# A change to a kernel

A Trainium2 kernel in raw Bass. Each change is traced through the code before it is run; then its result is given, and at the end why.

## The inputs

From the reference program:

~~~python
kernel_name = 'mk_early_fusion_d2_tok_img512_r4_e7622a'
~~~

The reference program's inputs, by name, type and shape:

~~~text
x: float32 [16, 3, 96, 96]
txt: float32 [16, 512, 128]
L0_tok_w: float32 [128, 768]
L0_tok_b: float32 [128]
L0_attn_W1: float32 [128, 640]
L0_attn_b1: float32 [640]
L0_attn_W2: float32 [256, 128]
L0_attn_b2: float32 [128]
L0_attn_gamma: float32 [2, 128]
L0_attn_beta: float32 [2, 128]
L0_attn_norm_scale: float32 []
L0_ffn_W_router: float32 [128, 32]
L0_ffn_b_router: float32 [32]
L0_ffn_W_up: float32 [8, 128, 341]
L0_ffn_b_up: float32 [8, 341]
L0_ffn_W_down: float32 [32, 341, 128]
L0_ffn_b_down: float32 [32, 128]
L1_attn_Wqkv: float32 [384, 128]
L1_attn_gamma: float32 [384]
L1_attn_beta: float32 [384]
L1_attn_Wproj: float32 [128, 128]
L1_attn_bproj: float32 [128]
L1_ffn_ln_scale: float32 [128]
L1_ffn_ln_bias: float32 [128]
L1_ffn_shared_in_w: float32 [512, 128]
L1_ffn_shared_out_w: float32 [128, 256]
L1_ffn_shared_out_b: float32 [128]
L1_ffn_expert_in_w: float32 [512, 128]
L1_ffn_expert_out_weight: float32 [8, 128, 256]
L1_ffn_expert_out_bias: float32 [8, 128]
L1_ffn_group_gate_w: float32 [2, 128]
L1_ffn_expert_gate_w: float32 [8, 128]
L1_ffn_group_bias: float32 [2]
L1_ffn_expert_bias: float32 [8]
~~~

## The kernel

This version passes the check below. Parts that the changes do not touch are left out, as marked.

~~~python
import concourse.bass as bass
from concourse import mybir
from contextlib import ExitStack
import numpy as np
F32 = mybir.dt.float32
BF16 = mybir.dt.bfloat16
I32 = mybir.dt.int32
F32R = mybir.dt.float32r
ALU = mybir.AluOpType
ACT = mybir.ActivationFunctionType
AX = mybir.AxisListType
B = 16
P = 128
TEXT = 512
PATCHES = 36
S = TEXT + PATCHES
NT = B * S
# ... lines 18 to 22 left out
NGRP = 4
SEG = NT // NGRP
SEGP = -(-SEG // 32) * 32
TOPK = NT // NE
BLK = 8
CUTS = 4
WIDE = SEG // CUTS
ROUNDS = -(-(TOPK + BLK - 1) // BLK)
PLANES = 2 * NGRP * CUTS
DUMMY = 1 << 20
TRASH = NT
WORTH = 16384
GREATER = 65536
NROWS = NT + 448
ROWW = P + NE
DFF = 341
FT = [(0, 128), (128, 128), (256, DFF - 256)]
HEADS = 8
HD = 16
CT = 3
CH = CT * P
TILES = -(-NT // CH) * CT
# ... lines 45 to 50 stand in the diff
def _columns():
    at = 0
    for name, n in [("tok_b", 1), ("b2", 1), ("gamma", 2), ("beta", 2), ("norm", 1), ("b1_base", 1), ("b1_u", 2),
                    ("router_b", 1), ("bn_gamma", 3), ("bn_beta", 3), ("proj_b", 1), ("ln_scale", 1), ("ln_bias", 1),
                    ("up_b", 8 * 3), ("gate_b", 10)]:
        COLS[name] = (at, n)
        at += n
    return at
NCOLS = _columns()
MTILES = [(0, 128), (128, 128), (256, ROPE - 256)]
LN_TOTALS = {"centred": lambda n: 8 * NGRP, "evacuated": lambda n: 8 * NGRP, "squared": lambda n: 2 * NGRP,
             "var": lambda n: NGRP, "std": lambda n: NGRP * n, "rstd": lambda n: 3 * NGRP * n,
             "bc": lambda n: 4 * NGRP * n, "scaled": lambda n: 4 * NGRP * n, "joined": lambda n: 4 * NGRP * (n - 1), "eps": lambda n: n}
# ... lines 64 to 67 left out
def layernorm(nc, k, H, XN, variants, tag, gain=None):
    sets = NGRP
    with ExitStack() as st:
        sb = lambda n, s, d: st.enter_context(nc.sbuf_tensor(f"{tag}_{n}", s, d))
        ps = lambda n, s: st.enter_context(nc.psum_tensor(f"{tag}_{n}", s, F32))
# ... lines 73 to 80 left out
        centred, evacuated, squared, var_done, std_done, rstd_done, bc_done, scaled, joined, eps_set = (
# ... lines 82 to 90 left out
        def whole(t, i, g):
# ... lines 92 to 94 left out
        def _(pe):
            def center(i, n):
# ... lines 97 to 99 left out
                nc.tensor.matmul(xc_ps[c % 3][:, 0:HALF], k["center"][:], tokens(H, i, n // 2, n % 2),
# ... lines 101 to 154 left out
        def _(pool):
            def square(i, g):
# ... lines 157 to 159 left out
                nc.gpsimd.tensor_tensor(sq[g][:], whole(XN, i, g), whole(XN, i, g), ALU.mult).then_inc(squared, 1)
            def add_to_h(i, g):
                pool.wait_ge(scaled, scaled0 + 4 * nv * i + g + 1)
                nc.gpsimd.tensor_tensor(whole(H, i, g), whole(H, i, g), for_h[g][:], ALU.add).then_inc(joined, 1)
# ... lines 164 to 173 left out
        def _(dve):
            def invert(i):
                for v in range(nv):
# ... lines 177 to 181 left out
                    if gain is not None and v == nv - 1:
                        nc.vector.tensor_scalar(high[:], rstd[v][:], gain, None, ALU.mult).then_inc(rstd_done, 1)
                        dve.wait_ge(rstd_done, n + 2)
                        nc.vector.scalar_tensor_tensor(low[:], rstd[v][:], gain, high[:], ALU.mult, ALU.subtract).then_inc(rstd_done, 1)
                    else:
                        nc.vector.tensor_copy(high[:], rstd[v][:]).then_inc(rstd_done, 1)
                        dve.wait_ge(rstd_done, n + 2)
                        nc.vector.tensor_tensor(low[:], rstd[v][:], high[:], ALU.subtract).then_inc(rstd_done, 1)
            def scale(i):
                for v in range(nv):
                    for g in range(NGRP):
# ... lines 193 to 197 left out
                        if v < nv - 1:
                            dst = for_h[g][:]
                            if i > 0:
                                dve.wait_ge(joined, joined0 + 4 * (i - 1) + g + 1)
# ... lines 202 to 212 left out
def load_inputs(nc, x, k, H):
    with ExitStack() as st:
        sem = lambda n: nc.alloc_semaphore(f"in_{n}")
# ... lines 216 to 267 left out
        def _(dve):
# ... lines 269 to 271 left out
            for part in range(3):
                nc.vector.tensor_copy(bias_part[part][:], bias_rest[:]).then_inc(cut, 1)
                dve.wait_ge(cut, 2 * part + 2)
                if part < 2:
                    nc.vector.tensor_tensor(bias_rest[:], bias_rest[:], bias_part[part][:], ALU.subtract).then_inc(cut, 1)
# ... lines 277 to 286 left out
def gated_attention(nc, k, x, H, HN, moe_d):
    used = []
    with ExitStack() as st:
        sb = lambda n, s, d=F32: st.enter_context(nc.sbuf_tensor(f"ga_{n}", s, d))
        ps = lambda n, s: st.enter_context(nc.psum_tensor(f"ga_{n}", s, F32))
        sem = lambda n: used.append(nc.alloc_semaphore(f"ga_{n}")) or used[-1]
# ... lines 293 to 300 left out
        W1p = [sb(f"W1_{part}", [P, 5 * P], F32R) for part in range(2)]
# ... lines 302 to 311 left out
        zeros = sb("zeros", [P, NROWS // 4])
        zeros_set, filled = sem("zeros_set"), sem("filled")
# ... lines 314 to 321 left out
        met, hs_low, qk_low, w_cut = sem("met"), sem("hs_low"), sem("qk_low"), sem("w_cut")
        tail0, tail = MTILES[2]
# ... lines 324 to 326 left out
        W1, W2 = k["W1"], k["W2"]
# ... lines 328 to 342 left out
        def _(sp):
            sp.dma_start(cos[:], x["cos"]).then_inc(tables_in, 16)
            sp.dma_start(sin[:], x["sin"]).then_inc(tables_in, 16)
            rows_d, y_d, slots_d = moe_d
            sp.wait_ge(zeros_set, 1)
            w = NROWS // 4
            for sums in (y_d[0], y_d[1]):
                yv = sums.rearrange("(p r) d -> p (r d)", p=P)
                for c in range(4):
                    sp.dma_start(yv[:, c * w:(c + 1) * w], zeros[:]).then_inc(filled, 16)
            sp.dma_start(rows_d[NT:NROWS, :].rearrange("(p r) d -> p (r d)", p=64), zeros[0:64, 0:(NROWS - NT) * ROWW // 64]).then_inc(filled, 16)
            sp.dma_start(slots_d, x["empty_slots"]).then_inc(filled, 16)
            sp.wait_ge(filled, 16 * 10)
        @block.tensor
        def _(pe):
# ... lines 358 to 455 left out
            pe.wait_ge(w_cut, 2)
# ... lines 457 to 536 left out
        def _(pool):
            def keep_hn(b, p, first=False):
# ... lines 539 to 541 left out
                nc.gpsimd.tensor_copy(hs_tail[p][0][:, :, 0:tail], halves(batch(HN, b))[:, :, tail0:HALF]).then_inc(hs_ready, 1)
            def make(b, p, n, first=False):
# ... lines 544 to 547 left out
                pool.sem_inc(met, 1)
# ... lines 549 to 582 left out
            with pool.Fori(0, (B - 2) // 2) as i:
# ... lines 584 to 587 left out
        def _(dve):
            def rotate(b, p, g, first=False):
# ... lines 590 to 595 left out
                if g == TAIL_UNIT:
                    low, high = slice(0, GAP), slice(GAP, 2 * GAP)
# ... lines 598 to 605 left out
            def tokens_low(b, p):
                dve.wait_ge(hs_ready, b + 1)
                whole = halves(batch(HN, b))
                nc.vector.tensor_tensor(hs[p][1][:], whole, hs[p][0][:], ALU.subtract)
                nc.vector.tensor_tensor(hs_tail[p][1][:, :, 0:tail], whole[:, :, tail0:HALF], hs_tail[p][0][:, :, 0:tail], ALU.subtract).then_inc(hs_low, 1)
            def low_of(b, p, n):
                dve.wait_ge(qk_ready, 2 * b + n + 1)
                if n == 0:
                    last = nc.vector.tensor_tensor(q_parts[p][1][:], q[:], q_parts[p][0][:], ALU.subtract)
                else:
                    whole = halves(key[:])
                    nc.vector.tensor_tensor(key_parts[p][1][:], whole[:, :, 0:tail0], key_parts[p][0][:], ALU.subtract)
                    last = nc.vector.tensor_tensor(key_tail[p][1][:, :, 0:tail], whole[:, :, tail0:HALF], key_tail[p][0][:, :, 0:tail], ALU.subtract)
# ... lines 619 to 624 left out
            def residual(b):
                dve.wait_ge(w2_ps, b + 1)
                hb = halves(batch(H, b))
                nc.vector.scalar_tensor_tensor(hb, misc[:, :, 0:HALF], col("b2"), hb, ALU.add, ALU.add).then_inc(resid, 1)
            def units(b, p, first=False, final=False):
                for g in range(UNITS):
                    if g < UNITS - 1:
                        rotate(b, p, g + 1, first and g == 0)
                    elif not final:
                        rotate(b + 1, 1 - p, 0)
                    if g == 0 and not final:
                        tokens_low(b + 1, 1 - p)
                    if g == 2 and not first:
                        residual(b - 1)
                    if g in (2, 4):
# ... lines 640 to 656 stand in the diff
            with dve.Fori(0, (B - 2) // 2) as i:
                units(2 * i + 1, 1)
                units(2 * i + 2, 0)
            units(B - 1, 1, final=True)
            residual(B - 1)
    nc.clear_and_free_semaphores(used)
def moe_first(nc, k, x, H, moe_d):
    rows_d, y_d, slots_d = moe_d
    used = []
    with ExitStack() as st:
        sb = lambda n, s, d=F32: st.enter_context(nc.sbuf_tensor(n, s, d))
        gather_idx = sb("slot_tokens", [P, TILES], I32)
        scatter_idx = sb("slot_sums", [P, TILES], I32)
        with ExitStack() as chst:
            XN = chst.enter_context(nc.sbuf_tensor("XN2", [P, NT], F32))
            T = chst.enter_context(nc.sbuf_tensor("probs_by_token", [P, SEGP], F32))
            PR = chst.enter_context(nc.sbuf_tensor("probs_by_expert", [P, SEGP], F32))
            keys = chst.enter_context(nc.sbuf_tensor("prob_keys", [P, SEGP], F32))
            desc = chst.enter_context(nc.sbuf_tensor("token_order", [P, SEGP], F32))
            half_expert = chst.enter_context(nc.sbuf_tensor("half_expert", [P, P], F32))
            router_norm(nc, k, H, XN, T, PR, keys, desc, half_expert)
            choose_tokens(nc, k, x, XN, T, PR, keys, desc, half_expert, rows_d, slots_d, gather_idx, scatter_idx, used)
        run_experts(nc, k, x, gather_idx, scatter_idx, rows_d, y_d)
    add_rows(nc, k, H, y_d)
# ... lines 681 to 684 left out
def router_norm(nc, k, H, XN, T, PR, keys, desc, half_expert):
# ... lines 686 to 688 left out
    with ExitStack() as st:
        sb = lambda n, s, d=F32: st.enter_context(nc.sbuf_tensor(f"ln2_{n}", s, d))
        ps = lambda n, s: st.enter_context(nc.psum_tensor(f"ln2_{n}", s, F32))
# ... lines 692 to 703 left out
        (centred, evacuated, squared, var_done, std_done, rstd_done, bc_done, scaled, eps_set, logits, logits_out, soft,
         shifted, exps, lowered, summed, weighed, cut, numbered) = (k["ln2_sems"][n] for n in LN2_SEMS)
# ... lines 706 to 709 left out
        def whole(t, i, g):
# ... lines 711 to 722 left out
        def _(pe):
            def center(i, n):
# ... lines 725 to 727 left out
                nc.tensor.matmul(xc_ps[c % 2][:, 0:HALF], k["center"][:], tokens(H, i, n // 2, n % 2),
# ... lines 729 to 825 left out
        def _(pool):
            def square(i, g):
# ... lines 828 to 830 left out
                nc.gpsimd.tensor_tensor(sq[g][:], whole(XN, i, g), whole(XN, i, g), ALU.mult).then_inc(squared, 1)
            def lower(i):
                pool.wait_ge(lowered, i + 1)
                nc.gpsimd.tensor_tensor(blocks(i), blocks(i), wide(mx, i), ALU.subtract).then_inc(shifted, 1)
            def weigh(i):
                pool.wait_ge(summed, i + 1)
# ... lines 837 to 850 left out
        def _(dve):
            chain = [0]
            def link(ins):
                chain[0] += 1
                ins.then_inc(soft, 1)
                dve.wait_ge(soft, chain[0])
            def invert(i):
# ... lines 858 to 863 left out
                nc.vector.tensor_tensor(part_low[:], rstd[:], part_high[:], ALU.subtract).then_inc(rstd_done, 1)
# ... lines 865 to 874 left out
            def greatest(i):
                dve.wait_ge(logits_out, 2 * i + 2)
                link(nc.vector.transpose(part(T, i), part(L, i)))
                link(nc.vector.tensor_reduce(at(mx, i), blocks(i), AX.X, ALU.max))
                dve.sem_inc(lowered, 1)
            def total(i):
                dve.wait_ge(exps, i + 1)
                link(nc.vector.tensor_reduce(at(sm, i), blocks(i), AX.X, ALU.add))
                link(nc.vector.reciprocal(at(rs, i), at(sm, i)))
                dve.sem_inc(summed, 1)
# ... lines 885 to 910 left out
            nc.vector.tensor_tensor(blocks(3), blocks(3), wide(mx, 3), ALU.subtract).then_inc(shifted, 1)
# ... lines 912 to 916 left out
def choose_tokens(nc, k, x, XN, T, PR, keys, desc, half_expert, rows_d, slots_d, gather_idx, scatter_idx, used):
    with ExitStack() as st:
        sb = lambda n, s, d=F32: st.enter_context(nc.sbuf_tensor(f"ct_{n}", s, d))
        ps = lambda n, s: st.enter_context(nc.psum_tensor(f"ct_ps_{n}", s, F32))
        sem = lambda n: used.append(nc.alloc_semaphore(f"ct_s_{n}")) or used[-1]
        GROUPS = [(t, min(4, -(-(NT - t * P) // P))) for t in range(0, TILES, 4)]
        RB = 3
        rows = [sb(f"rows{p}", [P, 4, P]) for p in range(RB)]
# ... lines 925 to 944 left out
        high = sb("high", [P, CUTS, BLK])
        tok = sb("tok", [P, CUTS, BLK])
        ids = sb("ids", [P, CUTS, BLK], I32)
        row = sb("row", [P, CUTS], I32)
        open_ = sb("open", [P, 1])
        n_left_f = sb("n_left_f", [1, 1])
        n_left = sb("n_left", [1, 1], I32)
# ... lines 952 to 958 stand in the diff
        (step, counted, summed, probs_out, rounds_known, id_ready, id_sent, lists_in, lists_f,
         turned, extra, met, id_free) = (sem(n) for n in ("step", "counted", "summed", "probs_out", "rounds_known",
                                            "id_ready", "id_sent", "lists_in", "lists_f", "turned", "extra", "met", "id_free"))
        step2, counted2, summed2, left_known = (sem(n) for n in ("step2", "counted2", "summed2", "left_known"))
        T3 = T[:].rearrange("p (j e) -> p j e", e=32)
        group_row = k["group_row"]
        BITS = 30
# ... lines 966 to 980 left out
        def _(dve):
            chain = [0]
            def link(ins):
                chain[0] += 1
                ins.then_inc(step, 1)
                dve.wait_ge(step, chain[0])
            dve.sem_inc(id_free, 1)
            nc.vector.memset(bit[:], 1 << (LOW - 1))
            nc.vector.memset(trial[:], float(1 << (EARLY - 1)) - 0.5)
            def narrow(i, at, step, counted, summed):
# ... lines 991 to 993 left out
                dve.wait_ge(summed, i + 1)
# ... lines 995 to 1002 left out
            for i in range(EARLY):
# ... lines 1004 to 1008 left out
                nc.vector.tensor_tensor(trial[:], raised[:], lost[:], ALU.subtract).then_inc(trial_set, 1)
# ... lines 1010 to 1013 left out
            dve.wait_ge(summed, 1)
            nc.vector.tensor_scalar(open_[:], tot[:, 0:1], float(TOPK), None, ALU.is_gt).then_inc(counted, 1)
            dve.wait_ge(summed, 2)
            link(nc.vector.reduce_max(n_left_f[:], blk_ps[:], AX.X))
            link(nc.vector.tensor_scalar(n_left[:], n_left_f[:], float(BITS - EARLY - 1), 1.0, ALU.mult, ALU.add))
            dve.sem_inc(left_known, 1)
            left = nc.vector.value_load(n_left[0:1, 0:1], min_val=1, max_val=BITS - EARLY)
            with dve.Fori(0, left) as i:
# ... lines 1022 to 1030 left out
            link(nc.vector.scalar_tensor_tensor(n_gt[:], balance[:], float(WIDE), n_ge[:], ALU.add, ALU.subtract))
            link(nc.vector.tensor_tensor(n_eq[:], n_ge[:], n_gt[:], ALU.subtract))
            nc.vector.tensor_reduce(tot_gt[:], n_gt[:], AX.X, ALU.add).then_inc(counted, 1)
            nc.vector.tensor_reduce(tot_eq[:], n_eq[:], AX.X, ALU.add).then_inc(counted, 1)
# ... lines 1035 to 1045 left out
            dve.wait_ge(summed, N1 + 1)
            link(nc.vector.tensor_scalar(room[:], tot[:, 1:2], -1.0, float(TOPK), ALU.mult, ALU.add))
            link(nc.vector.tensor_tensor(room[:], room[:], tot[:, 2:3], ALU.subtract))
# ... lines 1049 to 1051 left out
            nc.vector.tensor_reduce(tot_take[:], take[:], AX.X, ALU.add).then_inc(counted, 1)
# ... lines 1053 to 1057 left out
            dve.wait_ge(summed, N1 + 2)
# ... lines 1059 to 1066 left out
            nc.vector.tensor_reduce(most[:], n_blk[:], AX.X, ALU.max).then_inc(counted, 1)
            nc.vector.tensor_scalar(cut_high[:], skip[:], -1.0, worth, ALU.mult, ALU.add)
            link(nc.vector.tensor_tensor(flat[:], flat[:], skip[:], ALU.subtract))
            link(nc.vector.tensor_tensor(cut_low[:], cut_high[:], take[:], ALU.subtract))
# ... lines 1071 to 1082 left out
            dve.wait_ge(summed, N1 + 3)
            link(nc.vector.reduce_max(n_round_f[:], blk_ps[:], AX.X))
            link(nc.vector.tensor_copy(n_round[:], n_round_f[:]))
            dve.sem_inc(rounds_known, 1)
# ... lines 1087 to 1089 left out
            with dve.Fori(0, steps) as i:
# ... lines 1091 to 1093 left out
                for c in range(CUTS):
                    dve.wait_ge(step, at + c + 1)
                    dve.sem_inc(met_dve, 1)
                    nc.vector.match_replace(V[:, c, :], top[:, c, :], V[:, c, :], -1.0).then_inc(step, 1)
                dve.wait_ge(step, at + CUTS)
                nc.vector.tensor_scalar(high[:], top[:], float(GREATER // 2), float(GREATER), ALU.is_gt, ALU.mult).then_inc(step, 1)
                dve.wait_ge(step, at + 2 * CUTS + 1)
                nc.vector.scalar_tensor_tensor(tok[:], high[:], float(WORTH + 1), top[:], ALU.add, ALU.subtract).then_inc(step, 1)
                dve.wait_ge(id_free, i + 1)
                dve.wait_ge(step, at + 2 * CUTS + 2)
                nc.vector.tensor_copy(row[:], to_row[:, :, bass.ds(i, 1)].rearrange("p c o -> p (c o)")).then_inc(step, 1)
# ... lines 1105 to 1112 stand in the diff
        @block.scalar
        def _(act):
            for i in range(EARLY):
                act.wait_ge(trial_set, i + 1)
                if i > 0:
                    act.wait_ge(trial_summed, i)
                nc.scalar.activation(junk[:], keys[:, ON_DVE:SEGP], ACT.Sign, bias=trial[:], scale=-1.0, accum_out=signs[:]).then_inc(by_act, 1)
            act.wait_ge(thr_known, 1)
# ... lines 1121 to 1124 left out
            for n, (t, count) in enumerate(GROUPS):
# ... lines 1126 to 1128 left out
                q = min(P, NT - t * P)
                nc.scalar.activation(rows[n % RB][0:q, 0:count, :], row_ps[n % 2][0:q, 0:count * P].rearrange("p (t d) -> p t d", t=count),
                                     ACT.Copy).then_inc(row_kept, 1)
        @block.tensor
        def _(pe):
            def total(i, counted, summed):
                pe.wait_ge(counted, i + 1)
                nc.tensor.matmul(tot[:, 0:1], k["same_expert"][:], cnt[:], start=True, stop=True).then_inc(summed, 1)
# ... lines 1137 to 1141 left out
            total(0, counted, summed)
            pe.wait_ge(counted, 2)
            nc.tensor.matmul(blk_ps[:], open_[:], k["ident"][:], start=True, stop=True).then_inc(summed, 1)
            pe.wait_ge(left_known, 1)
            left = nc.tensor.value_load(n_left[0:1, 0:1], min_val=1, max_val=BITS - EARLY)
            with pe.Fori(0, left) as i:
# ... lines 1148 to 1151 left out
            nc.tensor.matmul(tot[:, 2:3], k["earlier_group"][:], tot_eq[:], start=True, stop=True).then_inc(summed, 1)
            pe.wait_ge(counted, N1 + 3)
            nc.tensor.matmul(tot[:, 3:4], k["earlier_group"][:], tot_take[:], start=True, stop=True).then_inc(summed, 1)
            pe.wait_ge(counted, N1 + 4)
            nc.tensor.matmul(blk_ps[:], most[:], k["ident"][:], start=True, stop=True).then_inc(summed, 1)
            for n, (t, count) in enumerate(GROUPS):
                if n >= 2:
                    pe.wait_ge(row_kept, n - 1)
                for m in range(count):
                    q = min(P, NT - (t + m) * P)
# ... lines 1162 to 1168 stand in the diff
            part = SEG - 32 * whole
            for g in range(NGRP):
                q0 = slice(32 * g, 32 * g + 32)
                sp.dma_start(rows_d[g * SEG:g * SEG + 32 * whole, P:ROWW].rearrange("(j t) e -> t j e", t=32),
                             T3[q0, 0:whole, :]).then_inc(probs_out, 16)
                sp.dma_start(rows_d[g * SEG + 32 * whole:(g + 1) * SEG, P:ROWW], T3[32 * g:32 * g + part, whole, :]).then_inc(probs_out, 16)
            for n, (t, count) in enumerate(GROUPS):
                sp.wait_ge(row_kept, n + 1)
                q = min(P, NT - t * P)
                sp.dma_start(rows_d[t * P:t * P + count * q, 0:P].rearrange("(t p) d -> p t d", p=q),
                             rows[n % RB][0:q, 0:count, :]).then_inc(row_stored[n % RB], 16)
            for p in range(RB):
# ... lines 1181 to 1188 stand in the diff
            steps = nc.gpsimd.value_load(n_round[0:1, 0:1], min_val=1, max_val=ROUNDS)
            with pool.Fori(0, steps) as i:
                pool.wait_ge(id_ready, i + 1)
                pool.sem_inc(met, 1)
                for p in range(CUTS):
                    nc.gpsimd.indirect_dma_start(out=slots_d, out_offset=bass.IndirectOffsetOnAxis(ap=row[:, p:p + 1], axis=0),
                                                 in_=ids[:, p, :], in_offset=None, bounds_check=PLANES * LIST_ROWS - 1,
                                                 oob_is_err=False).then_inc(id_sent, 16)
                pool.wait_ge(id_sent, 16 * CUTS * (i + 1))
                pool.sem_inc(id_free, 1)
            pool.sem_inc(extra, 1)
def run_experts(nc, k, x, gather_idx, scatter_idx, rows_d, y_d):
    with ExitStack() as st:
        sb = lambda n, s, d=F32: st.enter_context(nc.sbuf_tensor(f"ex_{n}", s, d))
        ps = lambda n, s: st.enter_context(nc.psum_tensor(f"ex_ps_{n}", s, F32))
        sem = lambda n: st.enter_context(nc.semaphore(f"ex_s_{n}"))
# ... lines 1205 to 1207 left out
        owners = [(P * t // TOPK, min(NE - 1, (P * t + P - 1) // TOPK)) for t in range(TILES)]
        NR, YR, LEAD, RING = 16, 12, 12, 8
        rows = [sb(f"rows{p}", [P, ROWW]) for p in range(NR)]
        xt = sb("xt", [P, TILES * P])
# ... lines 1212 to 1223 left out
        turned, xt_out, up_done, hid_done, down_done, tile_done, y_out, y_free, padded, shared = (
            sem(n) for n in ("turned", "xt_out", "up_done", "hid_done", "down_done", "tile_done", "y_out", "y_free", "padded", "shared"))
        sums = y_d.rearrange("c r d -> (c r) d")
# ... lines 1227 to 1241 left out
        def _(pool):
            of = {t: e for e in range(NE) for t in fresh[e]}
            confirmed = [0]
            def gather(t):
                nc.gpsimd.indirect_dma_start(out=rows[t % NR][:], out_offset=None, in_=rows_d,
                                             in_offset=bass.IndirectOffsetOnAxis(ap=gather_idx[:, t:t + 1], axis=0)).then_inc(landed[of[t] % RING], 16)
            def confirm(until):
# ... lines 1249 to 1251 left out
                if n > 0:
                    pool.sem_inc(y_free, n)
                    confirmed[0] = until
            def scatter(t):
# ... lines 1256 to 1259 left out
                nc.gpsimd.indirect_dma_start(out=sums, out_offset=bass.IndirectOffsetOnAxis(ap=scatter_idx[:, t:t + 1], axis=0),
# ... lines 1261 to 1269 left out
        def _(pe):
            def turn(e):
# ... lines 1272 to 1275 left out
                    last = nc.tensor.transpose(xt_ps[e % 2][:, n * P:(n + 1) * P], rows[t % NR][:, 0:P], k["ident"][:])
                last.then_inc(turned, 1)
            def project_up(e):
# ... lines 1279 to 1281 left out
                for f, (f0, m) in enumerate(FT):
# ... lines 1283 to 1286 left out
            def project_down(e):
                pe.wait_ge(hid_done, 3 * e + 3)
                pe.wait_ge(down_in[e % 2], 16 * (e // 2) + 16)
                for t in range(first_tile[e], last_tile[e] + 1):
# ... lines 1291 to 1295 left out
                    for f, (_, m) in enumerate(FT):
# ... lines 1297 to 1302 left out
                else:
                    pe.wait_ge(tile_done, last_tile[e] + 1)
                    pe.sem_inc(down_done, 1)
# ... lines 1306 to 1313 left out
        def _(act):
            at, _ = COLS["up_b"]
            act.wait_ge(padded, 1)
            for e in range(NE):
                act.wait_ge(turned, e + 1)
# ... lines 1319 to 1322 left out
                for f, (_, m) in enumerate(FT):
# ... lines 1324 to 1327 left out
        def _(dve):
# ... lines 1329 to 1335 left out
            for t in range(TILES):
# ... lines 1337 to 1340 left out
                prob = rows[t % NR][:, P + a:P + a + 1]
                if a != b:
                    nc.vector.tensor_scalar(share[:, 0:1], prob, k["owner"][:, 0, a:a + 1], None, ALU.mult).then_inc(shared, 1)
                    dve.wait_ge(shared, steps + 1)
                    nc.vector.scalar_tensor_tensor(share[:, 1:2], rows[t % NR][:, P + b:P + b + 1], k["owner"][:, 1, a:a + 1],
                                                   share[:, 0:1], ALU.mult, ALU.add).then_inc(shared, 1)
                    dve.wait_ge(shared, steps + 2)
                    steps += 2
                    prob = share[:, 1:2]
                nc.vector.tensor_scalar(y[t % YR][:], y_ps[t % 3][:, 0:P], prob, None, ALU.mult).then_inc(y_out, 1)
# ... lines 1351 to 1403 stand in the diff
    with ExitStack() as st:
        sb = lambda n, s, d=F32: st.enter_context(nc.sbuf_tensor(f"sa_{n}", s, d))
        QKV = sb("qkv", [P, 3, NT])
        scale = sb("scale", [P, 3])
        shift = sb("shift", [P, 3])
        with ExitStack() as lnst:
            XN = lnst.enter_context(nc.sbuf_tensor("XN3", [P, NT], F32))
            layernorm(nc, k, H, XN, [(1.0, 1e-5)], "ln3")
            project_qkv(nc, k, x, XN, QKV, scale, shift)
        attend(nc, k, x, H, QKV, scale, shift)
def project_qkv(nc, k, x, XN, QKV, scale, shift):
    with ExitStack() as st:
        sb = lambda n, s, d=F32: st.enter_context(nc.sbuf_tensor(f"pq_{n}", s, d))
        sem = lambda n: st.enter_context(nc.semaphore(f"pq_s_{n}"))
# ... lines 1418 to 1425 left out
        q_ps = [st.enter_context(nc.psum_tensor(f"pq_ps{n}", [P, 2, 512], F32)) for n in range(NQ)]
# ... lines 1427 to 1433 left out
        def _(pe):
            pe.sem_inc(projected, 1)
            pe.wait_ge(cut, 7)
            with pe.Fori(0, B // NQ) as i:
# ... lines 1438 to 1449 left out
        def _(act):
            act.sem_inc(kept, NQ)
            with act.Fori(0, B // NQ) as i:
                for m in range(NQ):
                    for t in range(3):
                        n = 3 * (NQ * i + m) + t
                        act.wait_ge(projected, n + 2)
                        act.sem_inc(met, 1)
                        nc.scalar.activation(QKV[:, t, bass.ds((NQ * i + m) * S, S)].rearrange("p (a b) -> p a b", a=2),
# ... lines 1459 to 1462 left out
        def _(dve):
            dve.wait_ge(w_in, 16)
            for part in range(3):
                nc.vector.tensor_copy(w3[:, part, :], w[:]).then_inc(cut, 1)
                dve.wait_ge(cut, 2 * part + 1)
                nc.vector.tensor_tensor(w[:], w[:], w3[:, part, :], ALU.subtract).then_inc(cut, 1)
                dve.wait_ge(cut, 2 * part + 2)
            nc.vector.memset(eps[:], 1e-5).then_inc(cut, 1)
            def spike(c, p):
                xb = XN[:, bass.ds(c * S, S)]
# ... lines 1473 to 1475 left out
                dve.sem_inc(met, 1)
                nc.vector.tensor_scalar(xb, xb, UPWARD, MAGIC, ALU.mult, ALU.add).then_inc(spiked, 1)
                dve.wait_ge(spiked, 2 * c + 1)
                nc.vector.tensor_scalar(spikes[p][:], xb, MAGIC, None, ALU.subtract).then_inc(spiked, 1)
            def count(c, m):
                for t in range(3):
                    n = 3 * c + t
                    dve.wait_ge(kept, NQ + n + 1)
                    dve.sem_inc(met, 1)
# ... lines 1485 to 1488 left out
            def first_spike(c, p):
# ... lines 1490 to 1494 left out
                nc.vector.tensor_scalar(spikes[p][:], xb, MAGIC, None, ALU.subtract).then_inc(spiked, 1)
# ... lines 1496 to 1517 left out
            nc.vector.tensor_tensor(shift[:], k["cols"][:, b0:b0 + 3], tmp[:], ALU.subtract).then_inc(cut, 1)
def attend(nc, k, x, H, QKV, scale, shift):
    with ExitStack() as st:
        sb = lambda n, s, d=F32: st.enter_context(nc.sbuf_tensor(f"at_{n}", s, d))
        sem = lambda n: st.enter_context(nc.semaphore(f"at_s_{n}"))
        QA = 256
        QR = S - 2 * QA
        KT = 5
# ... lines 1526 to 1539 left out
        ident = sb("ident", [P, P], BF16)
# ... lines 1541 to 1549 left out
        out_ps = [st.enter_context(nc.psum_tensor(f"at_out{j}", [P, 512], F32)) for j in range(2)]
# ... lines 1551 to 1558 left out
        turned = out_ps[0][:, 0:KT * P // 2].bitcast(BF16)
# ... lines 1560 to 1586 left out
        def _(pe):
            def score(b, m, T, half, first=False):
# ... lines 1589 to 1598 left out
                pe.sem_inc(met_pe, 1)
# ... lines 1600 to 1609 left out
            def weigh(b, m, T):
# ... lines 1611 to 1619 left out
                pe.sem_inc(met_pe, 1)
# ... lines 1621 to 1670 left out
        def _(act):
            def clip_high(b, m, T, first=False):
# ... lines 1673 to 1677 left out
                act.sem_inc(met_act, 1)
# ... lines 1679 to 1691 left out
            def out_rectify(b, m, j):
# ... lines 1693 to 1696 left out
                act.sem_inc(met_act, 1)
                nc.scalar.activation(out_r[j][:], out_ps[j][:, 0:width(j)], ACT.Relu, bias=vsum[m][:], scale=float(HD) ** -0.5).then_inc(out_relu, 1)
# ... lines 1699 to 1774 left out
        def _(dve):
            def clip_low(b, m, T, first=False):
# ... lines 1777 to 1781 left out
                dve.sem_inc(met, 1)
# ... lines 1783 to 1793 left out
            def sum_values(b, m):
# ... lines 1795 to 1797 left out
                dve.sem_inc(met, 1)
                nc.vector.tensor_reduce(vsum[m][64:P, :], vs[64:P, 0:S], AX.X, ALU.add).then_inc(sum_ready, 1)
            def settle_queries(b):
# ... lines 1801 to 1803 left out
                dve.sem_inc(met, 1)
                settle(nc.vector, qs[:], raw(Q, b)).then_inc(q_spiked, 1)
            def settle_out(b, j):
                dve.wait_ge(out_relu, 2 * b + j + 1)
                dve.sem_inc(met, 1)
# ... lines 1809 to 1812 left out
                dve.sem_inc(met, 1)
                settle(nc.vector, out_s[j][:], out_r[j][:]).then_inc(out_spiked, 1)
            def residual(b, j):
                dve.wait_ge(proj_ps, 2 * b + j + 1)
                hb = H[:, bass.ds(b * S + j * QA, width(j))]
                at, _ = COLS["proj_b"]
                dve.sem_inc(met, 1)
                nc.vector.scalar_tensor_tensor(hb, out_ps[j][:, 0:width(j)], k["cols"][:, at:at + 1], hb, ALU.add, ALU.add).then_inc(resid, 1)
# ... lines 1821 to 1846 left out
            nc.vector.tensor_copy(ident[:], k["ident"][:])
# ... lines 1848 to 1855 left out
            for part in range(3):
                nc.vector.tensor_copy(w3[:, part, :], w).then_inc(cut, 1)
                dve.wait_ge(cut, 2 * part + 1)
                nc.vector.tensor_tensor(w, w, w3[:, part, :], ALU.subtract).then_inc(cut, 1)
                dve.wait_ge(cut, 2 * part + 2)
            dve.sem_inc(ready, 1)
# ... lines 1862 to 1868 left out
        sb = lambda n, s, d=F32: st.enter_context(nc.sbuf_tensor(f"ff_{n}", s, d))
# ... lines 1870 to 1877 left out
def last_norm(nc, k, x, H, F, GL, high, low):
    sets = NGRP
    a, eps_value = 1.0 + 1e-5, 1e-10
    groups = [(t, min(16, TILES - t)) for t in range(0, TILES, 16)]
    with ExitStack() as st:
        sb = lambda n, s, d=F32: st.enter_context(nc.sbuf_tensor(f"ln4_{n}", s, d))
        ps = lambda n, s: st.enter_context(nc.psum_tensor(f"ln4_{n}", s, F32))
        sem = lambda n: st.enter_context(nc.semaphore(f"ln4_s_{n}"))
# ... lines 1886 to 1897 left out
        gates_in, loaded, affine, gated, turned, split, padded = (sem(n) for n in ("gates_in", "loaded", "affine", "gated", "turned", "split", "padded"))
# ... lines 1899 to 1902 left out
        def whole(t, i, g):
# ... lines 1904 to 1906 left out
        def _(sp):
            for name in weights:
                sp.dma_start(weights[name][:], x[name]).then_inc(loaded, 16)
            sp.wait_ge(padded, 1)
            sp.dma_start(gates[:, 0:10], x["gates"]).then_inc(gates_in, 16)
            sp.wait_ge(loaded, 16 * len(weights))
            sp.wait_ge(gates_in, 16)
        @block.tensor
        def _(pe):
# ... lines 1916 to 1944 left out
            def gate(n):
# ... lines 1946 to 1951 left out
                else:
                    pe.wait_ge(turned, n - 1)
# ... lines 1954 to 2006 left out
        def _(pool):
# ... lines 2008 to 2011 left out
            def square(i, g):
# ... lines 2013 to 2015 left out
                nc.gpsimd.tensor_tensor(sq[g][:], whole(F, i, g), whole(F, i, g), ALU.mult).then_inc(squared, 1)
            def split_weights(count):
                pool.wait_ge(loaded, 16 * len(weights))
# ... lines 2019 to 2033 left out
        def _(dve):
            def invert(i):
# ... lines 2036 to 2041 left out
                nc.vector.tensor_tensor(part_low[:], rstd[:], part_high[:], ALU.subtract).then_inc(rstd_done, 1)
# ... lines 2043 to 2052 left out
            def turn(n):
                t, count = groups[n]
                dve.wait_ge(gated, n + 1)
                nc.vector.transpose(GL[:, t:t + count, :].rearrange("p t e -> p (t e)"), logits_ps[n % 2][:, 0:32 * count]).then_inc(turned, 1)
            nc.vector.memset(gates[:], 0.0).then_inc(padded, 1)
            nc.vector.memset(F[:, NT:NTP], 0.0).then_inc(eps_set, 1)
# ... lines 2059 to 2067 left out
def mix_experts(nc, k, H, F, GL, high, low, out):
    with ExitStack() as st:
        sb = lambda n, s, d=F32: st.enter_context(nc.sbuf_tensor(f"mx_{n}", s, d))
        sem = lambda n: st.enter_context(nc.semaphore(f"mx_s_{n}"))
# ... lines 2072 to 2108 left out
        def _(sp):
            with sp.Fori(0, CHUNKS - 1) as c:
                sp.wait_ge(added, 2 * c + 3)
                sp.sem_inc(met, 1)
                sp.dma_start(out[:, bass.ds(c * CH, CH)], H[:, bass.ds(c * CH, CH)]).then_inc(stored, 16)
            sp.wait_ge(added, 2 * (CHUNKS - 1) + 3)
            sp.dma_start(out[:, (CHUNKS - 1) * CH:NT], H[:, (CHUNKS - 1) * CH:NT]).then_inc(stored, 16)
            sp.wait_ge(stored, 16 * CHUNKS)
        @block.tensor
        def _(pe):
# ... lines 2119 to 2146 left out
                    last = nc.tensor.transpose(r_ps[0:NEX + 1, t * P:(t + 1) * P], cnt_b[:, t, :], k["ident"][:])
# ... lines 2148 to 2159 left out
                    last = nc.tensor.transpose(r_ps[:, t * P:(t + 1) * P], R[p][t][:], k["ident"][:])
# ... lines 2161 to 2172 left out
            pe.sem_inc(cnt_ps, 1)
# ... lines 2174 to 2195 left out
        def _(pool):
            def keep(c):
                pool.wait_ge(cnt_ps, c + 1)
                nc.gpsimd.tensor_copy(cnt_b[:], cnt[:, bass.ds(c * CT, CT), :]).then_inc(cnt_kept, 1)
            def f_low_part(c, p):
                pool.wait_ge(f_high, c + 1)
                nc.gpsimd.tensor_tensor(f_parts[p][1][:], F[:, bass.ds(c * CH, CH)], f_parts[p][0][:], ALU.subtract).then_inc(f_low, 1)
            def hid_low_part(c, p, s):
                pool.wait_ge(high_done, 2 * c + 1 + (s == "S"))
                nc.gpsimd.tensor_tensor(h[s][p][1][:], hid[s][:], h[s][p][0][:], ALU.subtract).then_inc(low_done, 1)
# ... lines 2206 to 2220 left out
        def _(dve):
            def f_high_part(c, p):
                if not (isinstance(c, int) and c < 2):
                    dve.wait_ge(projected, 2 * c - 2)
                nc.vector.tensor_copy(f_parts[p][0][:], F[:, bass.ds(c * CH, CH)]).then_inc(f_high, 1)
# ... lines 2226 to 2232 left out
            def weigh(c, p, t):
# ... lines 2234 to 2240 left out
                nc.vector.tensor_reduce(R[p][t][:], weighted[:].rearrange("p e d -> p d e"), AX.X, ALU.add).then_inc(reduced, 1)
# ... lines 2242 to 2260 left out
            def route():
                chain = [0]
                def link(ins):
                    chain[0] += 1
                    ins.then_inc(step, 1)
                    dve.wait_ge(step, chain[0])
# ... lines 2267 to 2273 left out
                nc.vector.tensor_tensor(es[:], es[:], wide(mx, 4), ALU.subtract).then_inc(shifted, 1)
# ... lines 2275 to 2307 left out
            dve.sem_inc(weighed, 2)
            dve.sem_inc(added, 1)
# ... lines 2310 to 2314 left out
def build(nc, x, out):
    with ExitStack() as ctx:
        sb = lambda n, s, d=F32: ctx.enter_context(nc.sbuf_tensor(n, s, d))
        H = sb("H", [P, NTP])
# ... lines 2319 to 2327 left out
        moe_d = (nc.dram_tensor("token_rows", [NROWS, ROWW], F32, kind="Internal").ap(),
                 nc.dram_tensor("moe_sums", [2, NROWS, P], F32, kind="Internal").ap(),
                 nc.dram_tensor("expert_slots", [PLANES * LIST_ROWS, BLK], I32, kind="Internal").ap())
        with ExitStack() as st:
            k["W1"] = st.enter_context(nc.sbuf_tensor("W1_sb", [P, 5 * P], F32))
            k["W2"] = st.enter_context(nc.sbuf_tensor("W2_sb", [P, 2, P], F32))
            load_inputs(nc, x, k, H)
            HN = st.enter_context(nc.sbuf_tensor("HN", [P, NT], F32))
# ... lines 2336 to 2404 left out
    for t, (m0, rows) in enumerate(MTILES):
# ... lines 2406 to 2422 left out
~~~

## The check

Each version is built for the chip and then run in the instruction-level simulator with its race detector on. The run must end, and the outputs must be finite and agree with the reference within bounds. A version can fail by a data race, a semaphore race, a deadlock, NaN or inf, wrong values, a read of memory that it has not written, or a refusal by the build. The simulator fills memory that was never written with NaN and refuses most reads of bytes that still belong to an earlier tile.

## Change 1, to the kernel above

~~~diff
--- before.py
+++ after.py
@@ -45,6 +45,7 @@
 CHUNKS = TILES // CT
 NTP = TILES * P
 LIST_ROWS = NTP // BLK
+EVEN_TILES = TILES // 16 * 16
 NEX = 8
 BIAS_ROWS = NE + EXPAND // P
 COLS = {}
@@ -640,17 +641,17 @@
                         gate(b, p, g // 2 - 1, first)
                     if g in (2, 3) and not final:
                         low_of(b + 1, 1 - p, g - 2)
+            nc.vector.tensor_copy(W1p[0][:], W1[:]).then_inc(w_cut, 1)
+            dve.wait_ge(w_cut, 1)
+            nc.vector.tensor_tensor(W1p[1][:], W1[:], W1p[0][:], ALU.subtract).then_inc(w_cut, 1)
+            tokens_low(0, 0)
             for p in range(2):
                 for parts in (hs_tail[p], key_tail[p]):
                     for part in parts:
                         nc.vector.tensor_scalar(part[:, :, tail:GAP], halves(k["ident"][:, 0:2 * (GAP - tail)]), 0.0, None, ALU.mult)
-            nc.vector.memset(zeros[:], 0.0).then_inc(zeros_set, 1)
-            nc.vector.tensor_copy(W1p[0][:], W1[:]).then_inc(w_cut, 1)
-            dve.wait_ge(w_cut, 1)
-            nc.vector.tensor_tensor(W1p[1][:], W1[:], W1p[0][:], ALU.subtract).then_inc(w_cut, 1)
-            tokens_low(0, 0)
             low_of(0, 0, 0)
             low_of(0, 0, 1)
+            nc.vector.memset(zeros[:], 0.0).then_inc(zeros_set, 1)
             dve.wait_ge(tables_in, 32)
             rotate(0, 0, 0, True)
             units(0, 0, first=True)
@@ -952,7 +953,7 @@
         n_round_f = sb("n_round_f", [1, 1])
         n_round = sb("n_round", [1, 1], I32)
         lst_i = sb("lst_i", [TILES, PLANES, P], I32)
-        lst = sb("lst", [TILES, P])
+        lst = sb("lst", [TILES, PLANES // 2, P])
         tot = ps("tot", [P, 4])
         blk_ps = ps("blk", [1, P])
         idx_ps = ps("idx", [P, TILES])
@@ -1105,8 +1106,13 @@
                 nc.vector.tensor_tensor(ids[:], tok[:], wanted[:, :, bass.ds(i * BLK, BLK)], ALU.mult).then_inc(step, 1)
                 dve.wait_ge(step, at + PER)
                 dve.sem_inc(id_ready, 1)
-            dve.wait_ge(lists_in, 16)
-            nc.vector.tensor_reduce(lst[:], lst_i[:].rearrange("t l x -> t x l"), AX.X, ALU.add).then_inc(lists_f, 1)
+            dve.wait_ge(lists_in, 32)
+            n = PLANES // 2
+            link(nc.vector.tensor_tensor(lst[:, 0:n], lst_i[:, 0:n], lst_i[:, n:2 * n], ALU.add))
+            while n > 2:
+                n //= 2
+                link(nc.vector.tensor_tensor(lst[:, 0:n], lst[:, 0:n], lst[:, n:2 * n], ALU.add))
+            nc.vector.tensor_tensor(lst[:, 0:1], lst[:, 0:1], lst[:, 1:2], ALU.add).then_inc(lists_f, 1)
             dve.wait_ge(turned, 1)
             nc.vector.tensor_scalar_add(gather_idx[:], idx_ps[:], -1.0)
             nc.vector.tensor_tensor(scatter_idx[:], idx_ps[:], k["odd"][:], ALU.add)
@@ -1162,7 +1168,7 @@
                     last = nc.tensor.transpose(row_ps[n % 2][0:q, m * P:(m + 1) * P], XN[:, (t + m) * P:(t + m) * P + q], k["ident"][:])
                 last.then_inc(row_turned, 1)
             pe.wait_ge(lists_f, 1)
-            nc.tensor.transpose(idx_ps[:], lst[:], k["ident"][0:TILES, 0:TILES]).then_inc(turned, 1)
+            nc.tensor.transpose(idx_ps[:], lst[:, 0, :], k["ident"][0:TILES, 0:TILES]).then_inc(turned, 1)
         @block.sync
         def _(sp):
             whole = SEG // 32
@@ -1181,8 +1187,10 @@
                 sp.wait_ge(row_stored[p], 16 * len(GROUPS[p::RB]))
             sp.wait_ge(probs_out, 16 * 2 * NGRP)
             sp.wait_ge(extra, 1)
-            sp.dma_start(lst_i[:], slots_d.rearrange("(l t i) j -> t l (i j)", l=PLANES, t=TILES)).then_inc(lists_in, 16)
-            sp.wait_ge(lists_in, 16)
+            by_tile = slots_d.rearrange("(l t i) j -> t l (i j)", l=PLANES, t=TILES)
+            for t0, t1 in ((0, EVEN_TILES), (EVEN_TILES, TILES)):
+                sp.dma_start(lst_i[t0:t1], by_tile[t0:t1]).then_inc(lists_in, 16)
+            sp.wait_ge(lists_in, 32)
         @block.gpsimd
         def _(pool):
             pool.wait_ge(rounds_known, 1)
@@ -1351,53 +1359,47 @@
 def add_rows(nc, k, H, y_d):
     with ExitStack() as st:
         sem = lambda n: st.enter_context(nc.semaphore(f"ar_{n}"))
-        NBUF = 4
-        rows = [[st.enter_context(nc.sbuf_tensor(f"ar_rows{p}{q}", [P, 5, P], F32)) for q in range(2)] for p in range(NBUF)]
-        out_ps = [st.enter_context(nc.psum_tensor(f"ar_ps{p}", [P, 2, 512], F32)) for p in range(NBUF)]
+        NBUF, J = 4, 4
+        WIDTH = J * P
+        rows = [[st.enter_context(nc.sbuf_tensor(f"ar_rows{p}{q}", [P, J, P], F32)) for q in range(2)] for p in range(NBUF)]
+        out_ps = [st.enter_context(nc.psum_tensor(f"ar_ps{p}", [P, WIDTH], F32)) for p in range(NBUF)]
         turned, summed, joined = sem("turned"), sem("summed"), sem("joined")
         loaded = [sem(f"loaded{p}") for p in range(NBUF)]
-        tail = S - 4 * P
+        whole = NT // WIDTH
+        tail = NT - whole * WIDTH
+        groups = [(g * WIDTH, P, J) for g in range(whole)] + [(whole * WIDTH, tail, 1)] * (tail > 0)
         block = st.enter_context(nc.Block())
         @block.sync
         def _(sp):
-            sp.sem_inc(turned, NBUF)
-            with sp.Fori(0, B // NBUF) as i:
-                for p in range(NBUF):
-                    c = NBUF * i + p
-                    sp.wait_ge(turned, c + 1)
-                    for q in range(2):
-                        at = c * S
-                        sp.dma_start(rows[p][q][:, 0:4, :], y_d[q][bass.ds(at, 4 * P), :].rearrange("(t p) d -> p t d", p=P)).then_inc(loaded[p], 16)
-                        sp.dma_start(rows[p][q][0:tail, 4, :], y_d[q][bass.ds(at + 4 * P, tail), :]).then_inc(loaded[p], 16)
+            for g, (at, r, j) in enumerate(groups):
+                p = g % NBUF
+                if g >= NBUF:
+                    sp.wait_ge(turned, g - NBUF + 1)
+                for q in range(2):
+                    sp.dma_start(rows[p][q][0:r, 0:j, :], y_d[q][at:at + r * j, :].rearrange("(p j) d -> p j d", j=j)).then_inc(loaded[p], 16)
         @block.gpsimd
         def _(pool):
-            with pool.Fori(0, B // NBUF) as i:
-                for p in range(NBUF):
-                    pool.wait_ge(loaded[p], 64 * i + 64)
-                    for n, t in ((P, slice(0, 4)), (tail, slice(4, 5))):
-                        last = nc.gpsimd.tensor_tensor(rows[p][0][0:n, t], rows[p][0][0:n, t], rows[p][1][0:n, t], ALU.add)
-                    last.then_inc(joined, 1)
+            for g, (at, r, j) in enumerate(groups):
+                p = g % NBUF
+                pool.wait_ge(loaded[p], 32 * (g // NBUF) + 32)
+                nc.gpsimd.tensor_tensor(rows[p][0][0:r, 0:j], rows[p][0][0:r, 0:j], rows[p][1][0:r, 0:j], ALU.add).then_inc(joined, 1)
         @block.tensor
         def _(pe):
-            pe.sem_inc(summed, NBUF)
-            with pe.Fori(0, B // NBUF) as i:
-                for p in range(NBUF):
-                    c = NBUF * i + p
-                    pe.wait_ge(joined, c + 1)
-                    pe.wait_ge(summed, c + 1)
-                    for t in range(4):
-                        nc.tensor.transpose(out_ps[p][:, 0, t * P:(t + 1) * P], rows[p][0][:, t, :], k["ident"][:])
-                    nc.tensor.transpose(out_ps[p][:, 1, 0:tail], rows[p][0][0:tail, 4, :], k["ident"][0:tail, 0:tail]).then_inc(turned, 1)
+            for g, (at, r, j) in enumerate(groups):
+                p = g % NBUF
+                pe.wait_ge(joined, g + 1)
+                if g >= NBUF:
+                    pe.wait_ge(summed, g - NBUF + 1)
+                for t in range(j):
+                    last = nc.tensor.transpose(out_ps[p][:, t * r:(t + 1) * r], rows[p][0][0:r, t, :], k["ident"][0:r, 0:r])
+                last.then_inc(turned, 1)
         @block.vector
         def _(dve):
-            with dve.Fori(0, B // NBUF) as i:
-                for p in range(NBUF):
-                    c = NBUF * i + p
-                    dve.wait_ge(turned, NBUF + c + 1)
-                    for at, n, bank in ((0, 4 * P, 0), (4 * P, tail, 1)):
-                        hb = H[:, bass.ds(c * S + at, n)]
-                        last = nc.vector.tensor_tensor(hb, hb, out_ps[p][:, bank, 0:n], ALU.add)
-                    last.then_inc(summed, 1)
+            for g, (at, r, j) in enumerate(groups):
+                p = g % NBUF
+                dve.wait_ge(turned, g + 1)
+                hb = H[:, at:at + r * j].rearrange("d (p j) -> d p j", j=j)
+                nc.vector.tensor_tensor(hb, hb, out_ps[p][:, 0:r * j].rearrange("d (j p) -> d p j", j=j), ALU.add).then_inc(summed, 1)
 MAGIC = float(1 << 23)
 UPWARD = 1.0 + 2.0 ** -23
 def spiking_attention(nc, k, x, H):
~~~

### Trace

1. Hunks in order.
   - Constant `EVEN_TILES = TILES // 16 * 16`.
   - `gated_attention`, vector queue: the W1 split and `tokens_low(0, 0)` move ahead of the pad writes to `hs_tail` and `key_tail`. The `zeros` memset moves behind `low_of(0, 0, 1)`. Semaphores: `w_cut`, `hs_low`, `qk_low`, `zeros_set`.
   - `lst` grows from `[TILES, P]` to `[TILES, PLANES // 2, P]`.
   - The `tensor_reduce` over `lst_i` becomes a tree of adds through `link`, with `step`, `lists_f` and `lists_in` at 32.
   - The PE transpose reads `lst[:, 0, :]`.
   - The list load splits into two DMAs on `lists_in`.
   - `add_rows` is unrolled: `rows[p][q]` is `[P, 4, P]`, `out_ps[p]` is `[P, 512]`, and it uses `loaded`, `joined`, `turned`, `summed`.

2. Constants. S = 548 and NT = 16 * 548 = 8768. CH = 384, so TILES = 23 * 3 = 69. EVEN_TILES = 69 // 16 * 16 = 64. NTP = 8832, LIST_ROWS = 1104, PLANES = 2 * 4 * 4 = 32. TILES is defined above the new line, so the name resolves.

3. Reorder in `gated_attention`, `zeros`. The sync engine runs `sp.wait_ge(zeros_set, 1)` after issuing both table loads. The vector engine's `dve.wait_ge(tables_in, 32)` therefore does not depend on `zeros_set`. `low_of` waits on `qk_ready`, which comes from hidden code. No printed line makes `qk_ready` depend on `filled`, so no cycle appears.

4. Reorder, pads. Are the columns `tail:GAP` of `hs_tail[0]` written before PE reads them? Formerly the pads preceded both `w_cut` increments and the `hs_low` increment in `tokens_low(0, 0)`, so `pe.wait_ge(w_cut, 2)` covered them. Now `w_cut` reaches 2 and `hs_low` reaches 1 before the pads are issued. The next printed increment after the pads is inside `low_of`. The PE reads of `hs_tail` are left out, so whether they span the pad, and which wait precedes them, cannot be decided. This stays a possible race. For `key_tail[0]`, the low part is written by `low_of(0, 0, 1)` after the pads, a more comfortable position. Pool's write covers `0:tail` only and does not overlap the pads.

5. List DMAs. `by_tile[0:64]` goes to `lst_i[0:64]` and `by_tile[64:69]` to `lst_i[64:69]`. Together they cover partitions 0 to 68 once. Both increments go to `lists_in`, and both consumers wait for 32, the full sum. An intermediate mix of completions cannot reach 32, so the shared semaphore is sound. `sp.wait_ge(extra, 1)` still orders the load behind the Pool scatters.

6. Tree arithmetic. n starts at 16: `lst[:, 0:16] = lst_i[:, 0:16] + lst_i[:, 16:32]`. The loop takes n = 8, 4, 2, each folding `n:2n` into `0:n`, and stops at 2. The last add folds slot 1 into slot 0. All 32 planes are summed once. Values stay near NT, below 2^24, so the fp32 ALU is exact. Both inputs start at partition 0 in SBUF, so the quadrant rule is not touched. Writes in place are element for element. `lst` now takes 16 * 128 * 4 = 8192 bytes per partition instead of 512. The full total cannot be formed from the printed lines.

7. Tree ordering. Each add reads what the previous one wrote, so every pair is a same-engine read-after-write. Does `link` order them? Its body is `chain[0] += 1`, `ins.then_inc(step, 1)`, `dve.wait_ge(step, chain[0])`. That is a real wait only while `step` has received nothing but the counted links.

8. The round loop sits before the new code: `with dve.Fori(0, steps) as i:`. Its instructions also increment `step`: `match_replace(...).then_inc(step, 1)`, the `high`, `tok` and `row` writes, and the `ids` write. None of these goes through `link`. Waits inside use `at + c + 1`, `at + 2 * CUTS + 2` and `at + PER`. With CUTS = 4, the printed `at + 2 * CUTS + 2` is already 10, and `row` and `ids` follow, so a round adds about 12.

9. By hand: let C be `chain[0]` before the loop. After one round `step` is about C + 12. After 36 rounds (ROUNDS for TOPK = 274, if NE is 32) it would be about C + 432. `steps` is bounded below by 1 on the Pool side (`min_val=1`), and comes from `n_round` at run time. A Python counter in `chain` cannot follow a runtime trip count, and the printed loop body does not touch it.

10. After the loop, the first new link increments `step` and waits for C + 1. The value is already at least C + 12, so the wait passes before the add has completed. The next three wait for C + 2, C + 3 and C + 4, all met as well. Four links at most reach C + 4, below the increment of even one round. No wait in the tree therefore waits for its own add.

11. Consequence at n = 8: the second add reads `lst[:, 0:16]` while nothing orders it after the first add's write. The same holds for n = 4, n = 2 and the final add. The Trainium skill's VectorE page says that the DRAIN does not make a same-engine read-after-write safe without a semaphore, and that the tail of the earlier write can be read stale. Does another wait rescue it? Between the first link and the final add there are only these waits. `lists_f` is incremented only by the final add. The suspicion does not close: this is an unordered SBUF write and read on `lst`.

12. Is the final handover sound? PE waits `lists_f` 1 and transposes `lst[:, 0, :]`, shape [69, 128], into `idx_ps`. The shape fits and the final write is covered.

13. `add_rows` groups. WIDTH = 512, whole = 17, tail = 8768 - 8704 = 64, so there are 18 groups, the last being (8704, 64, 1). Source rows `(p j) d` put token `at + 4p + t` at `rows[p][t]`. The transpose writes it to column `t * r + p`. The vector add reads `d (j p) -> d p j` against H as `d (p j) -> d p j`. The orders agree, including g = 17 with r = 64.

14. `add_rows` semaphores. For g = 4, sync waits `turned` 1 before refilling buffer 0. Pool waits `loaded[0]` 64, which is both rounds of two DMAs. PE waits `joined` 5 and `summed` 1. For g = 17, p = 1, Pool waits 32 * 4 + 32 = 160, the sum of groups 1, 5, 9, 13, 17. A buffer's next loads are held behind `turned`, which follows `joined`, so counts do not mix. Each `out_ps[p]` is 2048 bytes, one bank, and its four transposes accumulate nothing. These places close.

15. Weighing. `add_rows`, the list DMAs and the tree's sums are sound. The pad reorder is a possible race with deciding lines hidden. The tree race holds whenever one round runs, because the `link` waits are already met by the loop's increments. It does not depend on hidden reads, and the stale counter gives no deadlock. The forecast is a data race, reported on `lst` in `choose_tokens`, or earlier on the `hs_tail` pads if PE reads them first.

Verdict before the run: it fails with a data race (chance of passing: 8 in 100).

### Result

The version failed with a data race.

~~~text
RaceCondition: Single-core race (core 0)
READ(ct_lst) without proper synchronization with prior op WRITE(ct_lst) which is DVE instruction #679, but this READ is only synchronized with DVE instructions through #678.
Prior Instruction I-3064 : DVE TensorTensor wait:S[ct_s_lists_in]>=32 out=[dt.float32@ct_lst_set:[[2048, 69], [1, 2048]]] in=[dt.int32@ct_lst_i_set:[[4096, 69], [1, 2048]], dt.int32@ct_lst_i_set+2048:[[4096, 69], [1, 2048]]] op=AluOpType.add  update:S[ct_s_step]++1
Current Instruction I-3066 : DVE TensorTensor wait:S[ct_s_step]>=57 out=[dt.float32@ct_lst_set:[[2048, 69], [1, 1024]]] in=[dt.float32@ct_lst_set:[[2048, 69], [1, 1024]], dt.float32@ct_lst_set+1024:[[2048, 69], [1, 1024]]] op=AluOpType.add  update:S[ct_s_step]++1
~~~

## Trying a fix

Step 10 found this fault. I-3066's `ct_s_step` >= 57 is its C + 1, so C is 56; rounds of the loop already passed it, leaving I-3064's write of `ct_lst` (DVE #679) unordered. The tree can use a count the loop never raises: `lists_f`, with PE waiting for all five adds.

~~~diff
--- before.py
+++ after.py
@@ -1108,10 +1108,11 @@
                 dve.sem_inc(id_ready, 1)
             dve.wait_ge(lists_in, 32)
-            n = PLANES // 2
-            link(nc.vector.tensor_tensor(lst[:, 0:n], lst_i[:, 0:n], lst_i[:, n:2 * n], ALU.add))
-            while n > 2:
+            n, folds = PLANES // 2, 1
+            nc.vector.tensor_tensor(lst[:, 0:n], lst_i[:, 0:n], lst_i[:, n:2 * n], ALU.add).then_inc(lists_f, 1)
+            while n > 1:
                 n //= 2
-                link(nc.vector.tensor_tensor(lst[:, 0:n], lst[:, 0:n], lst[:, n:2 * n], ALU.add))
-            nc.vector.tensor_tensor(lst[:, 0:1], lst[:, 0:1], lst[:, 1:2], ALU.add).then_inc(lists_f, 1)
+                dve.wait_ge(lists_f, folds)
+                nc.vector.tensor_tensor(lst[:, 0:n], lst[:, 0:n], lst[:, n:2 * n], ALU.add).then_inc(lists_f, 1)
+                folds += 1
             dve.wait_ge(turned, 1)
             nc.vector.tensor_scalar_add(gather_idx[:], idx_ps[:], -1.0)
@@ -1168,5 +1169,5 @@
                     last = nc.tensor.transpose(row_ps[n % 2][0:q, m * P:(m + 1) * P], XN[:, (t + m) * P:(t + m) * P + q], k["ident"][:])
                 last.then_inc(row_turned, 1)
-            pe.wait_ge(lists_f, 1)
+            pe.wait_ge(lists_f, PLANES.bit_length() - 1)
             nc.tensor.transpose(idx_ps[:], lst[:, 0, :], k["ident"][0:TILES, 0:TILES]).then_inc(turned, 1)
         @block.sync
~~~

With PLANES = 32 the adds have n = 16, 8, 4, 2 and 1. Each later add waits for the previous one's own increment, and `PLANES.bit_length() - 1` is 5, so PE waits for the last. No printed line outside the tree raises `lists_f`; a hidden one would break the count. A second fault in the unrolled `add_rows`, which runs later, remains possible, but the printed waits of `add_rows` close. Chance of passing: 87 in 100.

The patched version passed the check.

The run confirms the cure: with the five adds counted on `lists_f`, the version passes; it was not run on a chip. Each wait asks for just the preceding fold, and PE for the fifth, so no needless order is added and nothing of the change is given up. The forecast's open doubts, `add_rows` and the `hs_tail` pads, raised no report in this run, which tested neither hunk alone.

## Why change 1 failed

A wait orders a fold behind the one before it only if the count cannot be reached without that fold. `chain[0]` is fixed when the kernel is built, so `link` loses that property after a loop that raises `step` on its own. A separate count such as `lists_f` is one cure; a wait on `step` whose value took in the loop's increments would order the folds too. The single `tensor_reduce` needed no such wait: no DVE instruction read a partial `lst`, and PE waited on `lists_f`.

A chip is exposed too (not run): the VectorE page of the Trainium skill says the DRAIN does not make a same-engine read-after-write safe, and reports the tail of a just-written tile read stale.

The trace in hindsight. The forecast of a data race on `lst` was right, and steps 8 to 11 decided it.

The conclusion of step 10 does not need the 12 per round of step 8: the printed loop alone has four `match_replace` increments and four more for `high`, `tok`, `row` and `ids`, already above the C + 4 that matters.

Step 4 says that the next printed increment after the pads is inside `low_of`; the printed part of `low_of` shows none, and the next printed one is `zeros_set` on the memset. The pad doubt of step 4 is settled for the simulator: the patched version keeps that reorder and passes. Its `zeros`, list DMA and `add_rows` changes stand as well.

To carry over. When instructions are appended after a runtime-length loop and ordered by a helper that waits for a build-time count, check whether the loop raised the same semaphore outside that count; if so, a wait can be met before the instruction it is meant to wait for has completed.
